# Embedding, gated state-space convolution and a mixture of feed-forward experts

A Trainium2 kernel in raw Bass, and a series of changes to it. Each change is traced through the code, then its result is given.

Phase A walks four groups of 1024 tokens: Pool gathers embedding rows, PE projects and transposes, and ACT and DVE normalise, convolve and split values into high and low parts so that three matmuls stand for one product. Sixteen blocks of 16 channels then apply Toeplitz matrices that SP loads into a ring of ten slots, and the result is transposed and multiplied into `v_sb`. After that eight expert slots run, each but the last mixing the next expert's tokens while the present one passes through its old, shared and new hidden units. Buffers are reused by address: the tensors `zc_hi` to `sw_lo`, declared after `mem_t.close()`, take the place of `toep_l`, and the eight PSUM banks `ps` serve every phase. Explicit semaphores order all engines and DMAs.

## The inputs

The reference program's inputs, by name, type and shape:

~~~text
x: int32 [32, 128]
L0_tok_emb0: float32 [5000, 256]
L0_tok_emb1: float32 [10000, 64]
L0_tok_emb2: float32 [10000, 16]
L0_tok_emb3: float32 [7000, 4]
L0_tok_proj0: float32 [256, 256]
L0_tok_proj1: float32 [256, 64]
L0_tok_proj2: float32 [256, 16]
L0_tok_proj3: float32 [256, 4]
L0_attn_w1_w: float32 [256, 256]
L0_attn_w1_b: float32 [256]
L0_attn_v1_w: float32 [256, 256]
L0_attn_v1_b: float32 [256]
L0_attn_w2_w: float32 [256, 256]
L0_attn_w2_b: float32 [256]
L0_attn_conv_w: float32 [256, 1, 3]
L0_attn_A: float32 [256, 16]
L0_attn_B_ssm: float32 [256, 16]
L0_attn_C_ssm: float32 [256, 16]
L0_attn_D_ssm: float32 [256]
L0_ffn_t_emb: float32 [4, 256]
L0_ffn_sw1: float32 [256, 512]
L0_ffn_sb1: float32 [512]
L0_ffn_sw3: float32 [256, 512]
L0_ffn_sb3: float32 [512]
L0_ffn_sw2: float32 [512, 256]
L0_ffn_sb2: float32 [256]
L0_ffn_w1: float32 [8, 256, 256]
L0_ffn_b1: float32 [8, 256]
L0_ffn_w2: float32 [8, 256, 256]
L0_ffn_b2: float32 [8, 256]
~~~

## The kernel

This version passes the check below. Parts that the changes do not touch are left out, as marked.

~~~python
from contextlib import ExitStack
import concourse.bass as bass
from concourse import mybir
F32 = mybir.dt.float32
F32R = mybir.dt.float32r
F16 = mybir.dt.float16
I32 = mybir.dt.int32
ALU = mybir.AluOpType
ACT = mybir.ActivationFunctionType
AX_X = mybir.AxisListType.X
P = 128
BATCH, SEQ, D = 32, 128, 256
VOCAB = 32000
CAT = 384
KC = CAT // P
HALVES = D // P
RES = 8
GROUPS = BATCH * SEQ // (P * RES)
GTOK = P * RES
BLK = 512
STATES = 16
HS = 512
HR = 256
UNITS = 8
EMB_SCALE = float(D) ** 0.5
EPS = 1e-5
CH = 16
NQ = D // CH
TRIGHT, TLEFT = 4, 6
TRING = TRIGHT + TLEFT
YLEN = 256
PAIRS = CH // 2
HALF = SEQ // 2
C_W1B, C_V1B, C_CONV = 0, 2, 4
C_A, C_B, C_C, C_D = 10, 42, 74, 106
C_SB1, C_SB3, C_B1 = 108, 112, 116
NSMALL = 132
OLD, SHARED, NEW = range(3)
PLAN = [(OLD, 0, 0), (OLD, 1, 1), (SHARED, 0, 2), (SHARED, 1, 0), (SHARED, 2, 2), (SHARED, 3, 0), (NEW, 0, 2), (NEW, 1, 3)]
LEAD = 5
X1, V = range(2)
PROJ = [(X1, 0), (X1, 1), (V, 0), (X1, 2), (V, 1), (X1, 3), (V, 2), (V, 3)]
X1_AT = [PROJ.index((X1, g)) for g in range(4)]
def slot_of(r):
    return 3 * r % RES
def tower(nc, ids, table, small, rows, w_a, w_b, w_e, kernel_rows, h_rows, out):
    ctx = ExitStack()
    with ctx:
        _tower(nc, ctx, ids, table, small, rows, w_a, w_b, w_e, kernel_rows, h_rows, out)
def _tower(nc, ctx, ids, table, small, rows, w_a, w_b, w_e, kernel_rows, h_rows, out):
    def sem(name):
        return ctx.enter_context(nc.semaphore(name))
    def sb(stack, name, shape, dt, side):
        return stack.enter_context(nc.sbuf_tensor(name, shape, dt, side=side))
    R, L = "right", "left"
# ... lines 56 to 100 left out
    mem_a.close()
    mem_t = ExitStack()
    toep_l = sb(mem_t, "toep_l", [P, TLEFT, PAIRS, SEQ, 2, 2], F16, L)
    mem_t.close()
    zc_hi = sb(ctx, "zc_hi", [P, GROUPS, HALVES, P], F32R, L)
    zc_lo = sb(ctx, "zc_lo", [P, GROUPS, HALVES, P], F32R, L)
    ex0_hi = sb(ctx, "ex0_hi", [P, 2, BLK], F32R, L)
    ex0_lo = sb(ctx, "ex0_lo", [P, 2, BLK], F32R, L)
    h_in = sb(ctx, "h_in", [P, 2, GROUPS, D], F32, L)
    sw_hi = sb(ctx, "sw_hi", [P, 6, BLK], F32R, L)
    sw_lo = sb(ctx, "sw_lo", [P, 6, BLK], F32R, L)
    ex1_hi = sb(ctx, "ex1_hi", [P, 2, BLK], F32R, L)
    ex1_lo = sb(ctx, "ex1_lo", [P, 2, BLK], F32R, L)
    stage = sb(ctx, "stage", [P, 4, BLK], F32, L)
    mem_y = ExitStack()
    y_sb = sb(mem_y, "y_sb", [P, BATCH, D], F32, L)
    mem_y.close()
    ssm_mem.close()
    h2_sb = sb(ctx, "h2_sb", [P, 2, GROUPS, D], F32, R)
    h2n = sb(ctx, "h2n", [P, 4, D], F32, R)
    h2nT_hi = sb(ctx, "h2nT_hi", [P, 2, HALVES, BLK], F32R, R)
    h2nT_lo = sb(ctx, "h2nT_lo", [P, 2, HALVES, BLK], F32R, R)
    hid_hi = sb(ctx, "hid_hi", [P, 4, BLK], F32R, R)
    hid_lo = sb(ctx, "hid_lo", [P, 4, BLK], F32R, R)
    act_out = sb(ctx, "act_out", [P, 4, BLK], F32, R)
    o_sb = sb(ctx, "o_sb", [P, 2, GROUPS, D], F32, R)
    ex_hi, ex_lo = [ex0_hi, ex1_hi], [ex0_lo, ex1_lo]
    ps = [ctx.enter_context(nc.psum_tensor(f"ps{i}", [P, BLK], F32)) for i in range(8)]
    CATP, EMBP, HNP, XP, MM = ps[0:2], ps[2:4], ps[4], ps[5], ps[6:8]
    ids_in = sem("ids_in")
    vec_in = sem("vec_in")
    wa_in = sem("wa_in")
    rows_in = sem("rows_in")
    ident_step = sem("ident_step")
    half_set = sem("half_set")
    pad_zero = sem("pad_zero")
    row_zero = sem("row_zero")
    wa_hi = sem("wa_hi")
    wa_lo = sem("wa_lo")
    wv_lo_done = sem("wv_lo_done")
    abar_done = sem("abar_done")
    k_step = sem("k_step")
    k_pool = sem("k_pool")
# ... lines 144 to 166 left out
    mm_evac = sem("mm_evac")
    mid_done = sem("mid_done")
    conv_left = sem("conv_left")
    conv_done = sem("conv_done")
    sil_done = sem("sil_done")
    x_turned = sem("x_turned")
    x_hi_done = sem("x_hi_done")
    x_lo_done = sem("x_lo_done")
    toep_in = [sem(f"toep_in{s}") for s in range(TRING)]
    ssm_done = sem("ssm_done")
    y_low = sem("y_low")
    y_done = sem("y_done")
    yt_filled = sem("yt_filled")
    z_done = sem("z_done")
    piece_sem = [sem(f"piece_in{n}") for n in range(9)]
    w_hi_done = sem("w_hi_done")
    w_lo_done = [sem("w_lo_dve"), sem("w_lo_pool")]
    ex_in = [sem(f"ex_in{s}") for s in range(2)]
    ex_hi_done = sem("ex_hi_done")
    ex_done = sem("ex_done")
    h_back = [sem(f"h_back{s}") for s in range(2)]
    h_biased = sem("h_biased")
    zc_hi_done = sem("zc_hi_done")
# ... lines 190 to 210 left out
    def f32(ap):
        return ap.bitcast(F32)
    def need(eng, signal, count, passed=None, value=1):
        if isinstance(count, int):
            if count > 0:
                eng.wait_ge(signal, count)
            return
        if passed is not None:
            eng.compute_val(count)
            eng.wait_ge(passed, value)
        eng.wait_ge(signal, count)
    def phase_a(i):
        def there(back):
            return 0 <= i - back < GROUPS if isinstance(i, int) else True
        out_ = []
        def add(name, back, index):
            if there(back):
                out_.append((name, i - back if back else i, index))
        def behind(name, r, lag, positions=range(RES)):
            at = (r - 3 - lag) % RES
            if at in positions:
                add(name, 1 if r >= 3 + lag else 2, positions.index(at))
# ... lines 233 to 237 left out
            def add_norm():
                if r % 2:
                    add("norm", back, pair)
                    add("norm", back, pair + 1)
# ... lines 242 to 260 left out
    def need_hn(eng, i, r):
        if isinstance(i, int) and i <= 0:
            if i == 0:
                eng.wait_ge(hn_first, r + 1)
        else:
            need(eng, hn_done, RES * (i - 1) + r + 1)
    def run_phase_a(eng, tasks):
        def body(i):
            for name, group, index in phase_a(i):
                if name in tasks:
                    tasks[name](group, index)
        body(0)
        body(1)
        with eng.Fori(2, GROUPS) as i:
            body(i)
        body(GROUPS)
        body(GROUPS + 1)
    K_FIRST = 1 + 2 * 5 + 1
    BIAS_STEPS = 1 + 2 * RES
    def hn_bank():
        return HNP[:, :].rearrange("c (r h p) -> c h p r", r=2, h=HALVES)
    def hnT_at(t, i, pair):
        v = t[:, bass.ds(i & 1, 1), :, :].rearrange("c o h (p r) -> c (o h) p r", r=RES)
        return v[:, :, :, 2 * pair:2 * pair + 2]
    def x_bank():
        return XP[:, :].rearrange("u (b c) -> u c b", b=4)
    def x_at(t, i, u):
        k, half = u // 2, u % 2
        return t[:, half * P:(half + 1) * P, bass.ds(8 * i + 4 * k, 4)]
    def toep(q):
        slot = q % TRING
        return toep_r[:, slot, :, :, :, :] if slot < TRIGHT else toep_l[:, slot - TRIGHT, :, :, :, :]
    def y_part(q, bank, w):
        v = ps[2 * (q % 2) + bank][:, :].rearrange("t (c w b) -> t b w c", w=2, b=BATCH)
        return v[:, :, w, :]
    def y_at(q, bank):
        first = q * CH + bank * CH // 2
        return y_sb[:, :, first:first + CH // 2]
    def yt_bank(u):
        return ps[4 * (1 - u // 8) + u % 4]
    def tr2_bank(e, g):
        bank = ps[5 if isinstance(e, int) and e == 0 and g % 2 else 7]
        return bank[:, 0:D].rearrange("c (h p) -> c h p", h=HALVES)
    def w2_bank(e, g):
        return ps[(4, 5, 6, 3)[g] if isinstance(e, int) and e == 0 else 6]
    def z_cols(e, g):
        r = (3 * e) & (RES - 1)
        v = v_sb[:, :, g * GTOK:(g + 1) * GTOK].rearrange("c h (p r) -> c h r p", r=RES)
        return v[:, :, bass.ds(r, 1), :].rearrange("c h o p -> c h (o p)")
    free = o_sb[:, :, :, :].rearrange("p a g c -> p (a g c)")
    raws = [raw_w2, stage[:, 2:4, :], stage[:, 0, :], stage[:, 1, :]] + [free[:, n * BLK:(n + 1) * BLK] for n in range(4)]
    raws += [stage[:, 2:4, :]]
    his = [w2_hi[:, :, :].rearrange("p k n -> p (k n)"), ex1_hi[:, :, :]] + [sw_hi[:, n, :] for n in range(6)]
    los = [w2_lo[:, :, :].rearrange("p k n -> p (k n)"), ex1_lo[:, :, :]] + [sw_lo[:, n, :] for n in range(6)]
    his, los = his + [ex0_hi[:, :, :]], los + [ex0_lo[:, :, :]]
    sources = [w_b[:, 0, :], w_e[RES - 1]] + [w_b[:, n, :] for n in range(1, 7)] + [w_e[0]]
    LO_BY = (1, 1, 0, 0, 0, 0, 0, 0, 1)
    PIECES = [(raws[n], his[n], los[n], piece_sem[n], 16, LO_BY[n], LO_BY[:n + 1].count(LO_BY[n]), sources[n])
# ... lines 319 to 321 left out
    def _(sp):
# ... lines 323 to 325 left out
        def h_store(i, r):
            need(sp, h_done, RES * i + r + 1, ids_in, 16)
            sp.dma_start(h_rows[slot_of(r), :, bass.ds(i, 1), :].rearrange("p o c -> p (o c)"),
                         h_ring[:, r % 4, :]).then_inc(h_stored[r % 4], 16)
        def h_load(e, par):
            sp.dma_start(h_in[:, par, :, :],
                         h_rows[bass.ds(e, 1), :, :, :].rearrange("o p g c -> (o p) g c")).then_inc(h_back[par], 16)
        def toep_part(q, h, t):
            src = bass.AP(kernel_rows.tensor, q * PAIRS * 2 * YLEN + 2 * (h * HALF + t),
                          [[2, HALF], [2 * YLEN, PAIRS], [1, 2 * (SEQ - t)]])
            dst = toep(q)[h::2, :, t:, :, :].rearrange("p j t c w -> p j (t c w)").bitcast(F32)
            sp.dma_start(dst, src).then_inc(toep_in[q % TRING], 16)
        def toep_load(q):
            toep_part(q, 0, HALF if q >= TRING else 0)
            toep_part(q, 1, 0)
        def piece_in(n):
            raw, _, _, signal, _, _, _, src = PIECES[n]
            sp.dma_start(raw, src).then_inc(signal, 16)
        for r in range(RES):
            h_store(0, r)
            if r == 0:
                sp.dma_start(raw_a[:, KC * D:], w_a[:, KC * D:]).then_inc(wa_in, 16)
                piece_in(0)
        sp.dma_start(bias_row[:, 0:1, :], bass.AP(rows.tensor, D, [[0, P], [D, 1], [1, D]])).then_inc(rows_in, 16)
        sp.dma_start(bias_e[:, :, :], bass.AP(rows.tensor, 2 * D, [[0, P], [D, RES], [1, D]])).then_inc(rows_in, 16)
        for i in range(1, GROUPS - 1):
            for r in range(RES):
# ... lines 353 to 361 left out
        h_store(last, 2)
        sp.wait_ge(w_lo_done[1], 1)
        toep_load(3)
        h_store(last, 3)
# ... lines 366 to 381 left out
        for q in range(TRING, NQ):
            sp.wait_ge(ssm_done, 2 * (q - TRING + 1))
            toep_load(q)
        def store(e, par):
            need(sp, o_done, GROUPS * e + GROUPS, ids_in, 16)
            r = (3 * e) & (RES - 1)
            dst = out.rearrange("(g p r) c -> r p g c", p=P, r=RES)
            sp.dma_start(dst[bass.ds(r, 1), :, :, :].rearrange("o p g c -> (o p) g c"),
                         o_sb[:, par, :, :]).then_inc(stored[par], 16)
        def piece_used(n):
            sp.wait_ge(w_lo_done[PIECES[n][5]], PIECES[n][6])
        sp.wait_ge(bias_step, BIAS_STEPS)
        sp.dma_start(w2_bias, bass.AP(rows.tensor, 0, [[0, P], [D, 1], [1, D]])).then_inc(rows_in, 16)
        sp.wait_ge(ssm_done, 2 * (TRING - 3))
        h_load(0, 0)
        h_load(1, 1)
        piece_in(1)
        piece_in(2)
        piece_in(3)
        sp.wait_ge(ssm_done, 2 * NQ)
        for n in range(4, 8):
            piece_in(n)
        sp.wait_ge(w_lo_done[1], 3)
        piece_in(8)
        sp.wait_ge(h2_done, GROUPS)
        h_load(2, 0)
        store(0, 0)
        h_load(3, 1)
        with sp.Fori(0, 2) as i:
            store(2 * i + 1, 1)
            h_load(2 * i + 4, 0)
            store(2 * i + 2, 0)
            h_load(2 * i + 5, 1)
        store(RES - 3, 1)
        store(RES - 2, 0)
# ... lines 417 to 423 left out
    def _(pool):
# ... lines 425 to 429 left out
        def gather(i, r):
# ... lines 431 to 437 left out
            pool.indirect_dma_start(cat[:, r, :], None, table,
                                    bass.IndirectOffsetOnAxis(ap=x_ids[:, i, r:r + 1], axis=0),
                                    bounds_check=VOCAB - 1, oob_is_err=False).then_inc(gathered[r], 16)
        def power_pair(n, m):
            pool.wait_ge(eps_done, n // 2 + 1)
            nc.gpsimd.tensor_tensor(rstd[:, m:m + 2], rstd[:, m:m + 2], minus_half[:, :].broadcast_to([P, 2]),
                                    ALU.pow).then_inc(rstd_done, 2)
        def power_step(n, m, s_eps, s_rstd):
            need(pool, s_eps, n + 1, half_set)
            nc.gpsimd.tensor_tensor(rstd[:, m:m + 1], rstd[:, m:m + 1], minus_half[:, :], ALU.pow).then_inc(s_rstd, 1)
        k_steps = 0
        def k_link(ins):
            nonlocal k_steps
            k_steps += 1
            ins.then_inc(k_pool, 1)
        def double(k, first, n_states):
            n = 1 << k
            at = slice(first, first + n_states)
            by = abar[:, k, at].rearrange("p (s o) -> p s o", o=1).broadcast_to([P, n_states, n])
            k_link(nc.gpsimd.tensor_tensor(power[:, at, n:2 * n], power[:, at, 0:n], by, ALU.mult))
        def fold(half, first, width, keep):
            at = half * STATES + first
            k_link(nc.gpsimd.tensor_tensor(power[:, at:at + width, :], power[:, at:at + width, :],
                                           power[:, at + keep:at + keep + width, :], ALU.add))
        def kernel_step(n):
# ... lines 463 to 485 left out
            else:
                k_link(nc.gpsimd.tensor_tensor(row_lo, k_sum[:, :, :], row_hi, ALU.subtract))
                pool.wait_ge(k_pool, k_steps)
                pool.dma_start(kernel_rows, k_row[:, :, :, :].rearrange("p n c w -> p (n c w)").bitcast(F32)
                               ).then_inc(k_out, 16)
        def piece_lo(n):
            src, hi, lo, _, _, _, _, _ = PIECES[n]
            pool.wait_ge(w_hi_done, n + 1)
            nc.gpsimd.tensor_tensor(lo, src, f32(hi), ALU.subtract).then_inc(w_lo_done[1], 1)
        def wv_part(m):
            pool.wait_ge(wa_hi, 2)
            nc.gpsimd.tensor_tensor(wv_lo[:, m, :, :].rearrange("p k n -> p (k n)"),
                                    raw_a[:, (KC + 2 * m) * D:(KC + 2 * m + 2) * D],
                                    f32(wv_hi[:, m, :, :].rearrange("p k n -> p (k n)")),
                                    ALU.subtract).then_inc(wv_lo_done, 1)
# ... lines 501 to 526 left out
        def link(ins):
            nonlocal steps
            steps += 1
            ins.then_inc(bias_step, 1)
            pool.wait_ge(bias_step, steps)
        pool.wait_ge(bias_scaled, 5)
        pool.wait_ge(ssm_done, 1)
        link(nc.gpsimd.tensor_copy(bias_row[:, 1, :], bias_e[:, RES - 1, :]))
        for e in range(RES - 1, -1, -1):
# ... lines 536 to 538 left out
        assert steps == BIAS_STEPS
        def expert_in(n, par):
            x = (n + (RES - 1)) & (RES - 1)
            pool.dma_start(stage[:, 2 * par:2 * par + 2, :],
                           w_e[bass.ds(x, 1), :, :, :].rearrange("o p k n -> (o p) k n")).then_inc(ex_in[par], 16)
        def expert_split(n, par, times):
            to = 1 - par
            need(pool, ex_in[par], 16 * times - 16, half_set)
# ... lines 547 to 550 left out
            need(pool, ex_done, n - 1, half_set)
        def mixer_lo(e, g):
            need(pool, zc_hi_done, GROUPS * e + g + 1, half_set)
            nc.gpsimd.tensor_tensor(zc_lo[:, g, :, :], z_cols(e, g), f32(zc_hi[:, g, :, :]),
                                    ALU.subtract).then_inc(zc_lo_done, 1)
        def mixer_bias(e, par, g):
            need(pool, h2n_done, GROUPS * e + g + 1, half_set)
            at = h2_sb[:, par, g, :]
            nc.gpsimd.tensor_tensor(at, at, bias_e[:, bass.ds(e, 1), :].rearrange("p o c -> p (o c)"),
                                    ALU.add).then_inc(h2_biased, 1)
        def mixer_1():
            for g in range(2):
                mixer_lo(1, g)
                mixer_bias(0, 0, g)
            piece_lo(8)
            for g in range(GROUPS):
                power_step(GROUPS + g, g, eps2_done, rstd2_done)
                if g < 2:
                    mixer_bias(0, 0, g + 2)
                    mixer_lo(1, g + 2)
            add_w2_bias(0, 2)
            for g in range(GROUPS):
                mixer_bias(1, 1, g)
        def mixer(e, par, times):
            mixer_lo(e, 0)
            mixer_lo(e, 1)
            for g in range(GROUPS):
                power_step(GROUPS * e + g, g, eps2_done, rstd2_done)
                if g == GROUPS - 1 and times is not None:
                    add_w2_bias(1 - par, times)
                mixer_bias(e, par, g)
                if g + 2 < GROUPS:
                    mixer_lo(e, g + 2)
        def add_w2_bias(par, times):
            need(pool, h_back[par], 16 * times, half_set)
            at = h_in[:, par, :, :]
            nc.gpsimd.tensor_tensor(at, at, w2_bias[:, :, :].broadcast_to([P, GROUPS, D]), ALU.add).then_inc(h_biased, 1)
        def slot(e, par, times, load=True, bias=True):
            if isinstance(e, int) and e == 0:
                mixer_1()
            else:
                mixer(e + 1, 1 - par, times if bias else None)
            if load:
                expert_in(e + 3, 1 - par)
            need(pool, l2_done, UNITS * e + 2, half_set)
            expert_split(e + 2, par, times)
        def first_expert_lo(layer):
            if layer == 0:
                pool.wait_ge(w_hi_done, 2)
            nc.gpsimd.tensor_tensor(ex1_lo[:, layer, :], stage[:, 2 + layer, :], f32(ex1_hi[:, layer, :]),
                                    ALU.subtract).then_inc(w_lo_done[1], 1)
        pool.wait_ge(rows_in, 48)
        add_w2_bias(0, 1)
        add_w2_bias(1, 1)
        for g in range(GROUPS):
            mixer_lo(0, g)
        for g in range(GROUPS):
            power_step(g, g, eps2_done, rstd2_done)
        pool.wait_ge(h2n_done, GROUPS)
        first_expert_lo(0)
        first_expert_lo(1)
        pool.wait_ge(w_lo_done[0], LO_BY.count(0))
        expert_in(2, 0)
        slot(0, 0, 2)
        with pool.Fori(0, 2) as i:
            slot(2 * i + 1, 1, i + 2)
            slot(2 * i + 2, 0, i + 3)
        slot(5, 1, 4)
        slot(6, 0, 5, load=False, bias=False)
    @block.scalar
    def _(act):
        act.wait_ge(vec_in, 16)
        nc.scalar.activation(abar[:, 0, :], vec[:, C_A:C_A + 32], ACT.Sigmoid).then_inc(abar_done, 1)
        act.wait_ge(half_set, 1)
        nc.scalar.activation(warm_out[:, 0:1], zero[:, :], ACT.Silu)
        act.wait_ge(wa_in, 16)
        nc.scalar.copy(proj_hi[:, :, :].rearrange("p k n -> p (k n)"), raw_a[:, 0:KC * D]).then_inc(wa_hi, 1)
        def piece_hi(n):
            src, hi, _, signal, count, _, _, _ = PIECES[n]
            act.wait_ge(signal, count)
            nc.scalar.copy(hi, src).then_inc(w_hi_done, 1)
        def cat_hi(i, r):
# ... lines 633 to 635 left out
            if isinstance(i, int) and i == 1 and r >= 4:
                if r == 4:
                    act.wait_ge(rows_in, 32)
                    nc.scalar.mul(bias_row[:, 0, :], bias_row[:, 0, :], 0.5).then_inc(bias_scaled, 1)
                at = bias_e[:, 2 * r - 8:2 * r - 6, :]
# ... lines 641 to 643 left out
        def h_out(i, r):
# ... lines 645 to 649 left out
            if isinstance(i, int) and n == 0:
                act.wait_ge(mask_step, 2)
            in_vocab = mask[:, bass.ds(i, 1), r:r + 1].rearrange("p o r -> p (o r)")
            nc.scalar.activation(h_ring[:, r % 4, :], EMBP[r % 2][:, 0:D], ACT.Identity, scale=in_vocab).then_inc(h_done, 1)
        def norm(i, r):
            if not isinstance(i, int) or i:
                return
            act.wait_ge(shift_done, r + 1)
            need(act, hn_turned, r // 2 - 1)
            nc.scalar.activation(hn[:, r % 4, :], h_ring[:, r % 4, :], ACT.Identity, bias=shift[:, r % 4:r % 4 + 1],
                                 scale=rstd[:, r % 4:r % 4 + 1]).then_inc(hn_first, 1)
            if r == 5:
                act.wait_ge(wa_in, 32)
                nc.scalar.copy(wv_hi[:, :, :, :].rearrange("p a k n -> p (a k n)"), raw_a[:, KC * D:]).then_inc(wa_hi, 1)
        def hn_hi(i, pair):
            need(act, hn_turned, 4 * i + pair + 1)
            nc.scalar.copy(hnT_at(hnT_hi, i, pair), hn_bank()).then_inc(hnT_hi_done, 1)
        def x_hi_part(i, u, last_one=False):
            if isinstance(i, int) and i == GROUPS - 1 and u == 3 and not last_one:
                return
            need(act, x_turned, 4 * i + u + 1)
            nc.scalar.copy(x_at(x_hi, i, u), x_bank()).then_inc(x_hi_done, 1)
        def out_(i, at):
            kind, g = PROJ[at]
            need(act, mm_done, 8 * i + at + 1)
            k, half = g // 2, g % 2
            if kind == X1:
                need(act, sil_done, 4 * i + g - 1)
                src = MM[at % 2][:, :].rearrange("p (b t) -> p b t", t=SEQ)
                nc.scalar.activation(x_mid[:, g % 2, :, :], src, ACT.Identity, bias=mid_bias[:, half:half + 1],
                                     scale=vec[:, C_CONV + 3 * half + 1:C_CONV + 3 * half + 2])
                nc.scalar.activation(x_pad[:, g % 2, :, 1:SEQ + 1], src, ACT.Identity,
                                     bias=vec[:, C_W1B + half:C_W1B + half + 1]).then_inc(mm_evac, 1)
            else:
                dst = v_sb[:, half, bass.ds(i * GTOK + k * BLK, BLK)]
                nc.scalar.activation(dst, MM[at % 2][:, :], ACT.Silu,
                                     bias=vec[:, C_V1B + half:C_V1B + half + 1]).then_inc(mm_evac, 1)
        def silu(i, g):
            need(act, conv_done, 4 * i + g + 1)
            by_half = x_sil[:, g, :, :].rearrange("c b (k h) -> c b h k", h=2)
            mid = x_mid[:, g % 2, :, :].rearrange("c b (h k) -> c b h k", h=2)
            nc.scalar.activation(by_half[:, :, ::-1, ::-1], mid, ACT.Silu).then_inc(sil_done, 1)
        act.wait_ge(pad_zero, 1)
        run_phase_a(act, {"cat": cat_hi, "emb": h_out, "norm": norm, "hn": hn_hi, "x": x_hi_part, "out": out_, "silu": silu})
        for q in range(NQ):
            if q == 0:
                act.wait_ge(x_turned, 4 * GROUPS)
            for bank in range(2):
                act.wait_ge(ssm_done, 2 * q + bank + 1)
                nc.scalar.copy(y_at(q, bank), y_part(q, bank, 1)).then_inc(y_low, 1)
            if q == 1:
                x_hi_part(GROUPS - 1, 3, last_one=True)
        def zc(e, g):
            n = GROUPS * e + g
            if isinstance(e, int) and e == 0:
                act.wait_ge(z_done, 8 + 2 * g + 2)
            need(act, w2_done, n - 3)
            nc.scalar.copy(zc_hi[:, g, :, :], z_cols(e, g)).then_inc(zc_hi_done, 1)
        def turn2_hi(e, par, g):
            need(act, tr2_done, GROUPS * e + g + 1)
            nc.scalar.copy(h2nT_hi[:, par, :, g * P:(g + 1) * P], tr2_bank(e, g)).then_inc(h2nT_hi_done, 1)
        def activate(e, n):
# ... lines 712 to 720 left out
        def hidden_hi(e, n):
            kind, j, bank = PLAN[n]
            if kind == SHARED:
                need(act, gated, 4 * e + j + 1)
            else:
                need(act, act_done, UNITS * e + n + 1)
            nc.scalar.mul(hid_hi[:, n % 4, :], act_out[:, n % 4, :], 0.5 if kind == SHARED else 0.25).then_inc(hid_hi_done, 1)
        def slot(e, par, ahead, before):
            for n in range(UNITS):
                if ahead and 1 <= n <= 4:
                    zc(e + 1, n - 1)
                if n == 6:
                    nc.scalar.activation(warm_out[:, 1:2], zero[:, :], ACT.Gelu)
                activate(e, n)
                if n or before:
                    hidden_hi(*((e, n - 1) if n else (e - 1, UNITS - 1)))
                if ahead and 3 <= n <= 6:
                    turn2_hi(e + 1, 1 - par, n - 3)
                if n == 1 and isinstance(e, int) and e == 0:
                    piece_hi(8)
        for g in range(GROUPS):
            zc(0, g)
        nc.scalar.activation(warm_out[:, 1:2], zero[:, :], ACT.Gelu)
        for g in range(GROUPS):
            turn2_hi(0, 0, g)
            piece_hi(1 + g)
        for n in range(5, 8):
            piece_hi(n)
        slot(0, 0, True, False)
        with act.Fori(0, 3) as i:
            slot(2 * i + 1, 1, True, True)
            slot(2 * i + 2, 0, True, True)
        slot(RES - 1, 1, False, True)
        hidden_hi(RES - 1, UNITS - 1)
    @block.vector
    def _(dve):
        for r in range(RES):
            nc.vector.memset(cat[:, r, :], 0.0).then_inc(cat_zero, 1)
        steps = 0
        def link(ins):
            nonlocal steps
            steps += 1
            ins.then_inc(k_step, 1)
            dve.wait_ge(k_step, steps)
# ... lines 765 to 776 left out
        def square(k):
            link(nc.vector.tensor_tensor(abar[:, k + 1, :], abar[:, k, :], abar[:, k, :], ALU.mult))
        def double(k):
            n = 1 << k
            by = abar[:, k, :].rearrange("p (s o) -> p s o", o=1).broadcast_to([P, HALVES * STATES, n])
            link(nc.vector.tensor_tensor(power[:, :, n:2 * n], power[:, :, 0:n], by, ALU.mult))
            square(k)
        def last_square():
            square(5)
            assert steps == K_FIRST
# ... lines 787 to 799 left out
        def bn_stats(src, m, s_stats):
            nc.vector.bn_stats(stat[:, m, :], src).then_inc(s_stats, 1)
        def bn_aggr(n, m, s_stats, s_aggr):
            need(dve, s_stats, n + 1, pad_zero)
            nc.vector.bn_aggr(mv[:, m, :], stat[:, m, :]).then_inc(s_aggr, 1)
        def add_eps(n, m, s_aggr, s_eps):
            need(dve, s_aggr, n + 1)
            nc.vector.tensor_scalar(rstd[:, m:m + 1], mv[:, m, 1:2], EPS, None, ALU.add).then_inc(s_eps, 1)
        def normalize(n, src, dst, m, s_rstd, s_out):
            need(dve, s_rstd, n + 1)
            nc.vector.tensor_scalar(dst, src, mv[:, m, 0:1], rstd[:, m:m + 1], ALU.subtract, ALU.mult).then_inc(s_out, 1)
        def stats(i, r):
            n = RES * i + r
            need(dve, h_done, n + 1, pad_zero)
            bn_stats(h_ring[:, r % 4, :], r % 4, stats_done)
        def aggr(i, r):
            bn_aggr(RES * i + r, r % 4, stats_done, aggr_done)
        def eps(i, r):
            m = r % 4
            need(dve, aggr_done, RES * i + r + 2)
            nc.vector.tensor_scalar(rstd[:, m:m + 2], mv[:, m:m + 2, 1], EPS, None, ALU.add).then_inc(eps_done, 1)
        def norm(i, r):
            n = RES * i + r
            m = r % 4
            if isinstance(i, int) and i == 0:
                dve.wait_ge(rstd_done, n + 1)
                nc.vector.scalar_tensor_tensor(shift[:, m:m + 1], mv[:, m, 0:1], -1.0, rstd[:, m:m + 1], ALU.mult,
                                               ALU.mult).then_inc(shift_done, 1)
            else:
                normalize(n, h_ring[:, m, :], hn[:, m, :], m, rstd_done, hn_done)
        def hn_lo(i, pair):
            need(dve, hnT_hi_done, 4 * i + pair + 1)
            nc.vector.tensor_tensor(hnT_at(hnT_lo, i, pair), hn_bank(), f32(hnT_at(hnT_hi, i, pair)),
                                    ALU.subtract).then_inc(hnT_lo_done, 1)
        def x_lo_part(i, u, last_one=False):
            if isinstance(i, int) and i == GROUPS - 1 and u == 3 and not last_one:
                return
            need(dve, x_hi_done, 4 * i + u + 1)
            nc.vector.tensor_tensor(x_at(x_lo, i, u), x_bank(), x_at(x_hi, i, u), ALU.subtract).then_inc(x_lo_done, 1)
        def conv_before(i, g):
            c = C_CONV + 3 * (g % 2)
            need(dve, mm_evac, 8 * i + X1_AT[g] + 1)
            nc.vector.scalar_tensor_tensor(x_mid[:, g % 2, :, :], x_pad[:, g % 2, :, 0:SEQ], vec[:, c:c + 1],
                                           x_mid[:, g % 2, :, :], ALU.mult, ALU.add).then_inc(conv_left, 1)
        def conv_after(i, g):
            c = C_CONV + 3 * (g % 2)
            need(dve, conv_left, 4 * i + g + 1)
            nc.vector.scalar_tensor_tensor(x_mid[:, g % 2, :, :], x_pad[:, g % 2, :, 2:SEQ + 2], vec[:, c + 2:c + 3],
                                           x_mid[:, g % 2, :, :], ALU.mult, ALU.add).then_inc(conv_done, 1)
        run_phase_a(dve, {"cat": cat_lo, "stats": stats, "norm": norm, "aggr": aggr, "conv_left": conv_before, "eps": eps,
                            "conv_right": conv_after, "hn": hn_lo, "x": x_lo_part})
        def piece_lo(n):
            src, hi, lo, _, _, _, _, _ = PIECES[n]
            dve.wait_ge(w_hi_done, n + 1)
            nc.vector.tensor_tensor(lo, src, f32(hi), ALU.subtract).then_inc(w_lo_done[0], 1)
        def z_part(u):
            half, k = u // 8, u % 8
            dve.wait_ge(yt_filled, u + 1)
            at = v_sb[:, half, k * BLK:(k + 1) * BLK]
            nc.vector.tensor_tensor(at, yt_bank(u)[:, :], at, ALU.mult).then_inc(z_done, 1)
        for q in range(NQ):
            for bank in range(2):
                dve.wait_ge(y_low, 2 * q + bank + 1)
                nc.vector.tensor_tensor(y_at(q, bank), y_part(q, bank, 0), y_at(q, bank), ALU.add).then_inc(y_done, 1)
            if q == 1:
                x_lo_part(GROUPS - 1, 3, last_one=True)
            if q > NQ // 2:
                z_part(q - NQ // 2 - 1)
        z_part(NQ // 2 - 1)
        def mixer_out(e, par, g):
            n = GROUPS * e + g
            need(dve, w2_done, n + 1)
            need(dve, h_biased, e + 1)
            if g == 0:
                need(dve, o_done, GROUPS * (e - 1))
            at = h2_sb[:, par, g, :]
            nc.vector.tensor_tensor(at, w2_bank(e, g)[:, 0:D], h_in[:, par, g, :], ALU.add).then_inc(h2_done, 1)
            need(dve, h2_done, n + 1, pad_zero)
            bn_stats(at, g, stats2_done)
        def mixer_stats(e, g):
            n = GROUPS * e + g
            bn_aggr(n, g, stats2_done, aggr2_done)
            add_eps(n, g, aggr2_done, eps2_done)
        def mixer_norm(e, par, g):
            normalize(GROUPS * e + g, h2_sb[:, par, g, :], h2n[:, g, :], g, rstd2_done, h2n_done)
        def turn2_lo(e, par, g):
            need(dve, h2nT_hi_done, GROUPS * e + g + 1)
            nc.vector.tensor_tensor(h2nT_lo[:, par, :, g * P:(g + 1) * P], tr2_bank(e, g),
                                    f32(h2nT_hi[:, par, :, g * P:(g + 1) * P]), ALU.subtract).then_inc(h2nT_lo_done, 1)
# ... lines 889 to 894 left out
        def hidden_lo(e, n):
            kind, j, bank = PLAN[n]
            need(dve, hid_hi_done, UNITS * e + n + 1)
            nc.vector.scalar_tensor_tensor(hid_lo[:, n % 4, :], act_out[:, n % 4, :], 0.5 if kind == SHARED else 0.25,
                                           f32(hid_hi[:, n % 4, :]), ALU.mult, ALU.subtract).then_inc(hid_lo_done, 1)
        def finish(e, par, times):
            last_slot = isinstance(e, int) and e == RES - 1
            if last_slot:
# ... lines 903 to 907 left out
            for g in range(GROUPS):
                if last_slot and g == 2:
                    dve.wait_ge(l2_done, UNITS * RES)
                nc.vector.tensor_tensor(o_sb[:, par, g, :], ps[4 + g // 2][:, (g % 2) * D:(g % 2 + 1) * D],
                                        h2_sb[:, par, g, :], ALU.add).then_inc(o_done, 1)
        def slot(e, par, ahead, before, times=0):
            for n in range(UNITS):
                if n == 2 and before:
                    finish(e - 1, 1 - par, times)
                if ahead and 2 <= n <= 5:
                    mixer_out(e + 1, 1 - par, n - 2)
                    mixer_stats(e + 1, n - 2)
                gate(e, n)
                if n or before:
                    hidden_lo(*((e, n - 1) if n else (e - 1, UNITS - 1)))
                if ahead and 2 <= n <= 5:
                    mixer_norm(e + 1, 1 - par, n - 2)
                if ahead and 3 <= n <= 6:
                    turn2_lo(e + 1, 1 - par, n - 3)
        for u in range(8, 16):
            z_part(u)
        for g in range(GROUPS):
            mixer_out(0, 0, g)
            if g >= 1:
                mixer_norm(0, 0, g - 1)
            mixer_stats(0, g)
            if g >= 2:
                turn2_lo(0, 0, g - 2)
        mixer_norm(0, 0, 3)
        turn2_lo(0, 0, 2)
        turn2_lo(0, 0, 3)
        for n in range(2, 8):
            piece_lo(n)
        slot(0, 0, True, False)
        slot(1, 1, True, True)
        slot(2, 0, True, True)
        with dve.Fori(0, 2) as i:
            slot(2 * i + 3, 1, True, True, 16 * i + 16)
            slot(2 * i + 4, 0, True, True, 16 * i + 16)
        slot(RES - 1, 1, False, True, 16 * 3)
        hidden_lo(RES - 1, UNITS - 1)
        finish(RES - 1, 1, 16 * 3)
    @block.tensor
    def _(pe):
        def three(out_, hi, lo, rhs_hi, rhs_lo, start, stop, shared_bank=False):
            kw = {"skip_group_check": True} if shared_bank else {}
            nc.tensor.matmul(out_, hi, rhs_hi, start=start, stop=False, **kw)
            nc.tensor.matmul(out_, hi, rhs_lo, start=False, stop=False, **kw)
            return nc.tensor.matmul(out_, lo, rhs_hi, start=False, stop=stop, **kw)
# ... lines 957 to 972 left out
        def hn_turn(i, pair):
# ... lines 974 to 980 left out
            last.then_inc(hn_turned, 1)
        def x_turn(i, u, last_one=False):
            if isinstance(i, int) and i == GROUPS - 1 and u == 3 and not last_one:
                return
            need(pe, sil_done, 4 * i + u + 1)
            need(pe, x_lo_done, 4 * i + u)
            for b in range(4):
                last = nc.tensor.transpose(XP[:, b * P:(b + 1) * P], x_sil[:, u, b, :], ident[:, :])
            last.then_inc(x_turned, 1)
        def project(i, at):
            which, g = PROJ[at]
# ... lines 992 to 1004 left out
        def y_turn(u):
            half, k = u // 8, u % 8
            if k >= 4:
                pe.wait_ge(z_done, u - 3)
            for b in range(4):
                last = nc.tensor.transpose(yt_bank(u)[:, b * P:(b + 1) * P],
                                           y_sb[:, 4 * k + b, half * P:(half + 1) * P], ident[:, :])
            last.then_inc(yt_filled, 1)
        pe.wait_ge(x_lo_done, 15)
        pe.wait_ge(h_done, RES * GROUPS)
        for q in range(NQ):
            loads = q // TRING
            pe.wait_ge(toep_in[q % TRING], 32 * (1 + loads))
            for j in range(CH):
                c = q * CH + j
# ... lines 1020 to 1028 left out
                if k == CH // 2 - 1:
                    last.then_inc(ssm_done, 1)
            if q == 0:
                x_turn(GROUPS - 1, 3, last_one=True)
            if q == NQ // 2 - 1:
                pe.wait_ge(x_lo_done, 16)
            if q >= NQ // 2:
                if q == NQ // 2:
                    pe.wait_ge(y_done, NQ)
                y_turn(q - NQ // 2)
        def keep_awake(times):
            for _ in range(times):
                nc.tensor.matmul(ps[2][:, :], w2_hi[:, 0, 0:P], w2_hi[:, :, :], start=True, stop=True)
        def mixer_mm(e, g):
            n = GROUPS * e + g
            need(pe, zc_lo_done, n + 1)
            if not isinstance(e, int) or e:
                need(pe, h2_done, n)
            for k in range(HALVES):
                last = three(w2_bank(e, g)[:, 0:D], zc_hi[:, g, k, :], zc_lo[:, g, k, :],
                             w2_hi[:, k, :], w2_lo[:, k, :], k == 0, k == HALVES - 1)
            last.then_inc(w2_done, 1)
        def mixer_turn(e, g):
            n = GROUPS * e + g
            need(pe, h2n_done, n + 1)
            if isinstance(e, int) and e == 0:
                need(pe, h2nT_lo_done, g - 1)
                need(pe, h2_done, 2)
            else:
                need(pe, h2nT_lo_done, n)
            for half in range(HALVES):
                last = nc.tensor.transpose(tr2_bank(e, g)[:, half, :], h2n[:, g, half * P:(half + 1) * P],
                                           ident[:, :])
            last.then_inc(tr2_done, 1)
# ... lines 1063 to 1086 left out
        def second(e, par, n):
# ... lines 1088 to 1091 left out
            if n == 0 and isinstance(e, int) and e == 0:
                pe.wait_ge(w_lo_done[1], 3)
            if n == 2 and isinstance(e, int) and e == 0:
                pe.wait_ge(w_lo_done[0], LO_BY.count(0))
            if kind == SHARED:
                at = slice(j % 2 * D, (j % 2 + 1) * D)
# ... lines 1098 to 1108 left out
        def slot(e, par, ahead, before):
            need(pe, h2nT_lo_done, GROUPS * e + GROUPS)
            first_use = {0: (1, 2), 2: (0, 4), 6: (1, 4)} if isinstance(e, int) and e == 0 else {}
            for n in range(UNITS):
                if n in first_use:
                    pe.wait_ge(w_lo_done[first_use[n][0]], first_use[n][1])
                hidden(e, par, n)
                if ahead and 3 <= n <= 6:
                    mixer_turn(e + 1, n - 3)
                if n >= 2:
                    second(e, par, n - 2)
                elif before:
                    second(e - 1, 1 - par, UNITS - 2 + n)
                if ahead and 1 <= n <= 4:
                    mixer_mm(e + 1, n - 1)
        pe.wait_ge(y_done, 2 * NQ)
        for u in range(8, 16):
            y_turn(u)
        for g in range(GROUPS):
            mixer_mm(0, g)
        for g in range(GROUPS):
            keep_awake(3)
            mixer_turn(0, g)
        keep_awake(3)
        slot(0, 0, True, False)
        with pe.Fori(0, 3) as i:
            slot(2 * i + 1, 1, True, True)
            slot(2 * i + 2, 0, True, True)
        slot(RES - 1, 1, False, True)
        second(RES - 1, 1, UNITS - 2)
        second(RES - 1, 1, UNITS - 1)
def kernel(**inputs):
    import numpy as np
# ... lines 1142 to 1145 left out
    def tiles(w):
        k, n = w.shape
        return np.ascontiguousarray(w.reshape(k // P, P, n).transpose(1, 0, 2).reshape(P, -1))
    def cols(v):
        v = v.reshape(-1, P, v.size // v.shape[0] if v.ndim > 1 else 1)
        return v.transpose(1, 0, 2).reshape(P, -1)
    def pairs(v):
        return v.reshape(P, -1)
# ... lines 1154 to 1173 left out
    args = [nc.dram_tensor(f"{k}_dram", v.shape, mb.dt.from_np(v.dtype), kind="ExternalInput").ap()
            for k, v in arrays.items()]
    scratch = nc.dram_tensor("kernel_rows_dram", (P, 2 * YLEN), F32, kind="Internal").ap()
    h_rows = nc.dram_tensor("h_rows_dram", (RES, P, GROUPS, D), F32, kind="Internal").ap()
    out = nc.dram_tensor("out_dram", (BATCH * SEQ, D), F32, kind="ExternalOutput").ap()
# ... lines 1179 to 1182 left out
~~~

## The check

Each version is built for the chip and then run in the instruction-level simulator with its race detector on. The run must end, and the outputs must be finite and agree with the reference within bounds. A version can fail by a data race (a PSUM bank conflict among them), a semaphore race, a deadlock, NaN or inf, wrong values, a read of memory that it has not written, or a refusal by the build. The simulator fills memory that was never written with NaN and refuses most reads of bytes that still belong to an earlier tile.

## Change 1, to the kernel above

~~~diff
--- before.py
+++ after.py
@@ -1042,7 +1042,9 @@
         def mixer_mm(e, g):
             n = GROUPS * e + g
             need(pe, zc_lo_done, n + 1)
-            if not isinstance(e, int) or e:
+            if isinstance(e, int) and e == 0:
+                need(pe, h2_done, g - 2)
+            else:
                 need(pe, h2_done, n)
             for k in range(HALVES):
                 last = three(w2_bank(e, g)[:, 0:D], zc_hi[:, g, k, :], zc_lo[:, g, k, :],
@@ -1127,9 +1129,7 @@
         for g in range(GROUPS):
             mixer_mm(0, g)
         for g in range(GROUPS):
-            keep_awake(3)
             mixer_turn(0, g)
-        keep_awake(3)
         slot(0, 0, True, False)
         with pe.Fori(0, 3) as i:
             slot(2 * i + 1, 1, True, True)
~~~

The change makes `mixer_mm(0, 3)` wait for `h2_done` to reach 1 and removes the `keep_awake(3)` matmuls around the first expert's `mixer_turn` calls. Two things are to be checked: whether `h2_done` can reach 1 without any matmul that PE issues after that wait, and whether the turns and first `hidden` matmuls write their PSUM banks only after those banks' readers have finished.

`h2_done` is incremented only by the `tensor_tensor` in DVE's `mixer_out`. `mixer_out(0, 0, 0)` waits for `w2_done` 1 and `h_biased` 1. The first comes from `mixer_mm(0, 0)`, earlier in PE's program; the second comes from Pool's `add_w2_bias(0, 1)`, which waits for `rows_in` 48 and `h_back[0]` 16. The `z_part` calls ahead of it need `yt_filled` up to 16, and `y_turn(15)` precedes every `mixer_mm`. The wait for 1 closes no circle.

Turns write `ps[7]` for even g and `ps[5]` for odd g. `z_part(7)` read `ps[7]`, and `y_turn(15)` waited for `z_done` 12. `mixer_out(0, 0, 1)` read `ps[5]`, which `need(pe, h2_done, 2)` covers. Turns 2 and 3 wait for `h2nT_lo_done` 1 and 2.

The first `hidden` stands behind `h2nT_lo_done` 4, from `turn2_lo(0, 0, 3)`. Before that DVE itself waited for `h2_done` 4, so `ps[3]` has been read, and `zc(0, 3)` waited for `z_done` 16, which frees `ps[0]` to `ps[3]` of `z_part`. The removed matmuls wrote only `ps[2]` and signalled nothing.

Verdict: it passes the check.

Result: the version passed the check.

## Change 2, on top of change 1

This one passes the check and is taken as given; later changes start from it.

~~~diff
--- before.py
+++ after.py
@@ -302,7 +302,7 @@
         bank = ps[5 if isinstance(e, int) and e == 0 and g % 2 else 7]
         return bank[:, 0:D].rearrange("c (h p) -> c h p", h=HALVES)
     def w2_bank(e, g):
-        return ps[(4, 5, 6, 3)[g] if isinstance(e, int) and e == 0 else 6]
+        return ps[(4, 5, 6, 4)[g] if isinstance(e, int) and e == 0 else 6]
     def z_cols(e, g):
         r = (3 * e) & (RES - 1)
         v = v_sb[:, :, g * GTOK:(g + 1) * GTOK].rearrange("c h (p r) -> c h r p", r=RES)
@@ -394,10 +394,10 @@
         sp.dma_start(w2_bias, bass.AP(rows.tensor, 0, [[0, P], [D, 1], [1, D]])).then_inc(rows_in, 16)
         sp.wait_ge(ssm_done, 2 * (TRING - 3))
         h_load(0, 0)
-        h_load(1, 1)
         piece_in(1)
         piece_in(2)
         piece_in(3)
+        h_load(1, 1)
         sp.wait_ge(ssm_done, 2 * NQ)
         for n in range(4, 8):
             piece_in(n)
@@ -601,14 +601,13 @@
                                     ALU.subtract).then_inc(w_lo_done[1], 1)
         pool.wait_ge(rows_in, 48)
         add_w2_bias(0, 1)
-        add_w2_bias(1, 1)
+        first_expert_lo(0)
         for g in range(GROUPS):
             mixer_lo(0, g)
+        first_expert_lo(1)
         for g in range(GROUPS):
             power_step(g, g, eps2_done, rstd2_done)
-        pool.wait_ge(h2n_done, GROUPS)
-        first_expert_lo(0)
-        first_expert_lo(1)
+        add_w2_bias(1, 1)
         pool.wait_ge(w_lo_done[0], LO_BY.count(0))
         expert_in(2, 0)
         slot(0, 0, 2)
@@ -664,9 +663,7 @@
         def hn_hi(i, pair):
             need(act, hn_turned, 4 * i + pair + 1)
             nc.scalar.copy(hnT_at(hnT_hi, i, pair), hn_bank()).then_inc(hnT_hi_done, 1)
-        def x_hi_part(i, u, last_one=False):
-            if isinstance(i, int) and i == GROUPS - 1 and u == 3 and not last_one:
-                return
+        def x_hi_part(i, u):
             need(act, x_turned, 4 * i + u + 1)
             nc.scalar.copy(x_at(x_hi, i, u), x_bank()).then_inc(x_hi_done, 1)
         def out_(i, at):
@@ -692,13 +689,9 @@
         act.wait_ge(pad_zero, 1)
         run_phase_a(act, {"cat": cat_hi, "emb": h_out, "norm": norm, "hn": hn_hi, "x": x_hi_part, "out": out_, "silu": silu})
         for q in range(NQ):
-            if q == 0:
-                act.wait_ge(x_turned, 4 * GROUPS)
             for bank in range(2):
                 act.wait_ge(ssm_done, 2 * q + bank + 1)
                 nc.scalar.copy(y_at(q, bank), y_part(q, bank, 1)).then_inc(y_low, 1)
-            if q == 1:
-                x_hi_part(GROUPS - 1, 3, last_one=True)
         def zc(e, g):
             n = GROUPS * e + g
             if isinstance(e, int) and e == 0:
@@ -736,16 +729,16 @@
                     hidden_hi(*((e, n - 1) if n else (e - 1, UNITS - 1)))
                 if ahead and 3 <= n <= 6:
                     turn2_hi(e + 1, 1 - par, n - 3)
-                if n == 1 and isinstance(e, int) and e == 0:
-                    piece_hi(8)
+        piece_hi(1)
         for g in range(GROUPS):
             zc(0, g)
+            if g < 2:
+                piece_hi(2 + g)
         nc.scalar.activation(warm_out[:, 1:2], zero[:, :], ACT.Gelu)
         for g in range(GROUPS):
             turn2_hi(0, 0, g)
-            piece_hi(1 + g)
-        for n in range(5, 8):
-            piece_hi(n)
+            piece_hi(4 + g)
+        piece_hi(8)
         slot(0, 0, True, False)
         with act.Fori(0, 3) as i:
             slot(2 * i + 1, 1, True, True)
@@ -831,9 +824,7 @@
             need(dve, hnT_hi_done, 4 * i + pair + 1)
             nc.vector.tensor_tensor(hnT_at(hnT_lo, i, pair), hn_bank(), f32(hnT_at(hnT_hi, i, pair)),
                                     ALU.subtract).then_inc(hnT_lo_done, 1)
-        def x_lo_part(i, u, last_one=False):
-            if isinstance(i, int) and i == GROUPS - 1 and u == 3 and not last_one:
-                return
+        def x_lo_part(i, u):
             need(dve, x_hi_done, 4 * i + u + 1)
             nc.vector.tensor_tensor(x_at(x_lo, i, u), x_bank(), x_at(x_hi, i, u), ALU.subtract).then_inc(x_lo_done, 1)
         def conv_before(i, g):
@@ -861,8 +852,6 @@
             for bank in range(2):
                 dve.wait_ge(y_low, 2 * q + bank + 1)
                 nc.vector.tensor_tensor(y_at(q, bank), y_part(q, bank, 0), y_at(q, bank), ALU.add).then_inc(y_done, 1)
-            if q == 1:
-                x_lo_part(GROUPS - 1, 3, last_one=True)
             if q > NQ // 2:
                 z_part(q - NQ // 2 - 1)
         z_part(NQ // 2 - 1)
@@ -926,6 +915,8 @@
                     turn2_lo(e + 1, 1 - par, n - 3)
         for u in range(8, 16):
             z_part(u)
+        piece_lo(2)
+        piece_lo(3)
         for g in range(GROUPS):
             mixer_out(0, 0, g)
             if g >= 1:
@@ -935,9 +926,11 @@
                 turn2_lo(0, 0, g - 2)
         mixer_norm(0, 0, 3)
         turn2_lo(0, 0, 2)
+        piece_lo(4)
         turn2_lo(0, 0, 3)
-        for n in range(2, 8):
-            piece_lo(n)
+        piece_lo(5)
+        piece_lo(6)
+        piece_lo(7)
         slot(0, 0, True, False)
         slot(1, 1, True, True)
         slot(2, 0, True, True)
@@ -1036,9 +1029,6 @@
                 if q == NQ // 2:
                     pe.wait_ge(y_done, NQ)
                 y_turn(q - NQ // 2)
-        def keep_awake(times):
-            for _ in range(times):
-                nc.tensor.matmul(ps[2][:, :], w2_hi[:, 0, 0:P], w2_hi[:, :, :], start=True, stop=True)
         def mixer_mm(e, g):
             n = GROUPS * e + g
             need(pe, zc_lo_done, n + 1)
~~~

## Change 3, on top of change 2

~~~diff
--- before.py
+++ after.py
@@ -926,11 +926,9 @@
                 turn2_lo(0, 0, g - 2)
         mixer_norm(0, 0, 3)
         turn2_lo(0, 0, 2)
-        piece_lo(4)
         turn2_lo(0, 0, 3)
-        piece_lo(5)
-        piece_lo(6)
-        piece_lo(7)
+        for n in range(2, 8):
+            piece_lo(n)
         slot(0, 0, True, False)
         slot(1, 1, True, True)
         slot(2, 0, True, True)
@@ -1029,6 +1027,9 @@
                 if q == NQ // 2:
                     pe.wait_ge(y_done, NQ)
                 y_turn(q - NQ // 2)
+        def keep_awake(times):
+            for _ in range(times):
+                nc.tensor.matmul(ps[2][:, :], w2_hi[:, 0, 0:P], w2_hi[:, :, :], start=True, stop=True)
         def mixer_mm(e, g):
             n = GROUPS * e + g
             need(pe, zc_lo_done, n + 1)
~~~

The change replaces the separate DVE calls of `piece_lo` for pieces 4 to 7 by a loop over pieces 2 to 7 after `turn2_lo(0, 0, 3)`, and defines an uncalled `keep_awake`. Two things are to be checked: whether the raw data of pieces 2 and 3 is intact whenever `piece_lo` reads it, and whether each awaited count of `w_lo_done[0]` implies the pieces its waiter needs.

The raw data of pieces 2 and 3 lies in `stage[:, 0, :]` and `stage[:, 1, :]`. DVE now splits them twice, because the calls ahead of the first `mixer_out` remain. The next writer of those rows is Pool's `expert_in(2, 0)`, behind `pool.wait_ge(w_lo_done[0], LO_BY.count(0))`, a wait for 6. The increments come in the order of pieces 2, 3, 2, 3, 4, 5, 6, 7, so the last read of piece 3 is the fourth. `piece_in(8)` writes only `stage[:, 2:4, :]`. Both passes read intact data and store equal values.

In the version it starts from, count 4 meant pieces 2 to 5 and count 6 all six; now they mean 2 to 3 and 2 to 5. PE asks for 4 before `hidden` at n = 2, but at n = 1 `mixer_mm(1, 0)` waited for `zc_lo_done` 5, which Pool's `mixer_lo(1, 0)` gives after its wait for 6. `second(0, 0, 2)` runs at n = 4. At n = 2 `mixer_mm(1, 1)` waited for `h2_done` 5, from `mixer_out(1, 1, 0)`, which follows `piece_lo(7)` on VectorE's strict FIFO queue (the Trainium skill, PSUM).

Verdict: it passes the check.

Result: the version passed the check.

## Change 4, on top of change 2

~~~diff
--- before.py
+++ after.py
@@ -390,18 +390,22 @@
                          o_sb[:, par, :, :]).then_inc(stored[par], 16)
         def piece_used(n):
             sp.wait_ge(w_lo_done[PIECES[n][5]], PIECES[n][6])
+        sp.wait_ge(ssm_done, 2 * (TRING - 3))
+        sp.wait_ge(toep_in[(NQ - 2) % TRING], 48)
+        h_load(0, 0)
+        sp.wait_ge(toep_in[(NQ - 1) % TRING], 48)
+        piece_in(1)
+        sp.wait_ge(h_back[0], 16)
+        piece_in(2)
+        sp.wait_ge(piece_sem[1], 16)
+        piece_in(3)
         sp.wait_ge(bias_step, BIAS_STEPS)
         sp.dma_start(w2_bias, bass.AP(rows.tensor, 0, [[0, P], [D, 1], [1, D]])).then_inc(rows_in, 16)
-        sp.wait_ge(ssm_done, 2 * (TRING - 3))
-        h_load(0, 0)
-        piece_in(1)
-        piece_in(2)
-        piece_in(3)
-        h_load(1, 1)
         sp.wait_ge(ssm_done, 2 * NQ)
         for n in range(4, 8):
             piece_in(n)
-        sp.wait_ge(w_lo_done[1], 3)
+        h_load(1, 1)
+        sp.wait_ge(w_lo_done[1], 2)
         piece_in(8)
         sp.wait_ge(h2_done, GROUPS)
         h_load(2, 0)
@@ -559,15 +563,20 @@
             nc.gpsimd.tensor_tensor(at, at, bias_e[:, bass.ds(e, 1), :].rearrange("p o c -> p (o c)"),
                                     ALU.add).then_inc(h2_biased, 1)
         def mixer_1():
-            for g in range(2):
-                mixer_lo(1, g)
-                mixer_bias(0, 0, g)
+            mixer_lo(1, 0)
+            mixer_lo(1, 1)
+            pool.wait_ge(w_lo_done[0], 2)
+            expert_in(2, 0)
+            power_step(GROUPS, 0, eps2_done, rstd2_done)
             piece_lo(8)
-            for g in range(GROUPS):
+            mixer_lo(1, 2)
+            power_step(GROUPS + 1, 1, eps2_done, rstd2_done)
+            mixer_bias(0, 0, 0)
+            mixer_lo(1, 3)
+            for g in range(2, GROUPS):
                 power_step(GROUPS + g, g, eps2_done, rstd2_done)
-                if g < 2:
-                    mixer_bias(0, 0, g + 2)
-                    mixer_lo(1, g + 2)
+                mixer_bias(0, 0, g - 1)
+            mixer_bias(0, 0, GROUPS - 1)
             add_w2_bias(0, 2)
             for g in range(GROUPS):
                 mixer_bias(1, 1, g)
~~~

The change reorders and gates SP's loads, lowers the `w_lo_done[1]` wait before `piece_in(8)` to 2, and reorders `mixer_1`, adding `expert_in(2, 0)` there. Two things are to be checked: whether `piece_in(8)` writes `stage` only after both `first_expert_lo` calls have read it, and whether each `ex_in[0]` count in `expert_split` means that its expert's load into `stage` has landed.

`piece_in(8)` writes `stage[:, 2:4, :]`. `first_expert_lo(0)` raises `w_lo_done[1]` to 2; `first_expert_lo(1)`, four `mixer_lo` calls later, reads `stage[:, 3, :]` and raises it to 3. The wait for 2 leaves that read unordered, a second fault. `expert_in(2, 0)` is issued twice, before `slot(0, 0, 2)` and in `mixer_1`, so `ex_in[0]` reaches 32 without expert 4, while `expert_split(4, 0, 3)` waits for 32: a third. Both lie after `ssm_done` 32.

SP meets `sp.wait_ge(toep_in[(NQ - 2) % TRING], 48)` earlier, right behind its wait for `ssm_done` 14. The index is 14 % 10 = 4. `toep_load(4)` left the count at 32, and `toep_load(14)` issues two `toep_part` DMAs back to back, 16 each, towards the 64 that PE awaits. By the Trainium skill's DMA page, two DMAs in flight on one semaphore fill each other's count, so 48 can follow either part.

The wait therefore names no definite DMA, which is a semaphore race. A chip would not be harmed by this wait alone: `h_load(0, 0)` writes bytes 16384 onward of the space of `toep_l`, the slot of q = 6, which `ssm_done` 14 has closed.

Verdict: it fails with a semaphore race.

Result: the version failed with a semaphore race.

~~~text
SemaphoreRace: SP (I-174) waits for semaphore $159 toep_in4 >= 48, which can be met by SP (I-167) (incremented it to 48) and also by SP (I-168) (incremented it to 64): on hardware the wait may pass after either.
~~~
